# A change to a kernel

A Trainium2 kernel in Tile for eight cores. Each change is traced through the code before it is run; then its result is given, and at the end why.

## The reference

~~~python
import numpy as np
import jax
import jax.numpy as jnp
def _softmax(x, axis=-1):
    return jax.nn.softmax(x, axis=axis)
def _gelu(x):
    return jax.nn.gelu(x, approximate=True)
def _silu(x):
    return jax.nn.silu(x)
def _sigmoid(x):
    return jax.nn.sigmoid(x)
def _layernorm(x, axis=-1, eps=1e-05):
    m = jnp.mean(x, axis=axis, keepdims=True)
    v = jnp.var(x, axis=axis, keepdims=True)
    return (x - m) / jnp.sqrt(v + eps)
def _scatter_add(tgt, idx, src, axis=0):
    return tgt.at[idx].add(src)
def _segment_sum(src, seg, n):
    return jax.ops.segment_sum(src, seg, n)
kernel_name = 'mk_adaln_ffn_d1_seqx_r4_560e10'
def setup_float32(seed: int=0):
    np.random.seed(seed)
    _w = jnp.asarray
    def _rec_inputs():
        import jax
        import jax.numpy as jnp
        _rk = jax.random.key(0)
        x = 0.5 + 0.2887 * jax.random.normal(jax.random.fold_in(_rk, 1), (16, 256, 256), jnp.float32)
        _lenS = 256 - jax.random.randint(jax.random.fold_in(_rk, 7), (16,), 0, max(1, 256 // 4) + 1, jnp.int32)
        _lenS2 = 256 - jax.random.randint(jax.random.fold_in(_rk, 8), (16,), 0, max(1, 256 // 4) + 1, jnp.int32)
        condB_zX = jax.random.uniform(jax.random.fold_in(_rk, 11), (16,), jnp.float32, 0.0, 0.983423)
        condB_zY = jax.random.uniform(jax.random.fold_in(_rk, 12), (16,), jnp.float32, 0.0, 0.979075)
        condB_zR = jax.random.uniform(jax.random.fold_in(_rk, 13), (16,), jnp.float32, 0.0, 0.9968)
        return (x, condB_zX, condB_zY, condB_zR)
    x, condB_zX, condB_zY, condB_zR = _rec_inputs()
    def _L0_cond_setup():
        import jax, jax.numpy as jnp
        import numpy as np
        key = jax.random.key(0)
        k1, k2, k3, k4 = jax.random.split(key, 4)
        B, H, W = (64, 256, 256)
        return {'y': jax.random.uniform(k1, (B, H, W), dtype=jnp.float32), 'zX': jax.random.uniform(k2, (B, 1), dtype=jnp.float32), 'zY': jax.random.uniform(k3, (B, 1), dtype=jnp.float32), 'zR': jax.random.uniform(k4, (B, 1), dtype=jnp.float32), 'dx': 1, 'dy': 1}
    _L0_cond_all = _L0_cond_setup()
    _L0_cond_in = {k: v for k, v in _L0_cond_all.items() if k in ()}
    del _L0_cond_all
    def _L0_ffn_setup():
        import jax, jax.numpy as jnp
        import numpy as np
        S, B, H = (512, 1, 256)
        N_HEADS = 16
        HEAD_DIM = H // N_HEADS
        E, K, F = (8, 2, 512)
        EPS = 1e-05
        def layernorm(x, w, b):
            mu = jnp.mean(x, axis=-1, keepdims=True)
            var = jnp.mean(jnp.square(x - mu), axis=-1, keepdims=True)
            return (x - mu) * jax.lax.rsqrt(var + EPS) * w + b
        key = jax.random.key(0)
        ks = jax.random.split(key, 8)
        std = 0.02
        return {'x': jax.random.normal(ks[0], (S, B, H), dtype=jnp.float32), 'ln1_w': jnp.ones((H,), jnp.float32), 'ln1_b': jnp.zeros((H,), jnp.float32), 'in_proj_w': jax.random.normal(ks[1], (3 * H, H), jnp.float32) * std, 'in_proj_b': jnp.zeros((3 * H,), jnp.float32), 'out_proj_w': jax.random.normal(ks[2], (H, H), jnp.float32) * std, 'out_proj_b': jnp.zeros((H,), jnp.float32), 'ln2_w': jnp.ones((H,), jnp.float32), 'ln2_b': jnp.zeros((H,), jnp.float32), 'router_w': jax.random.normal(ks[3], (E, H), jnp.float32) * std, 'w1': jax.random.normal(ks[4], (E, H, F), jnp.float32) * std, 'w2': jax.random.normal(ks[5], (E, F, H), jnp.float32) * std}
    _L0_ffn_all = _L0_ffn_setup()
    _L0_ffn_in = {k: v for k, v in _L0_ffn_all.items() if k in ('ln1_w', 'ln1_b', 'in_proj_w', 'in_proj_b', 'out_proj_w', 'out_proj_b', 'ln2_w', 'ln2_b', 'router_w', 'w1', 'w2')}
    del _L0_ffn_all
    return {'x': x, 'condB_zX': condB_zX, 'condB_zY': condB_zY, 'condB_zR': condB_zR, 'L0_ffn_ln1_w': _L0_ffn_in['ln1_w'], 'L0_ffn_ln1_b': _L0_ffn_in['ln1_b'], 'L0_ffn_in_proj_w': _L0_ffn_in['in_proj_w'], 'L0_ffn_in_proj_b': _L0_ffn_in['in_proj_b'], 'L0_ffn_out_proj_w': _L0_ffn_in['out_proj_w'], 'L0_ffn_out_proj_b': _L0_ffn_in['out_proj_b'], 'L0_ffn_ln2_w': _L0_ffn_in['ln2_w'], 'L0_ffn_ln2_b': _L0_ffn_in['ln2_b'], 'L0_ffn_router_w': _L0_ffn_in['router_w'], 'L0_ffn_w1': _L0_ffn_in['w1'], 'L0_ffn_w2': _L0_ffn_in['w2']}
def reference_float32(x, condB_zX, condB_zY, condB_zR, L0_ffn_ln1_w, L0_ffn_ln1_b, L0_ffn_in_proj_w, L0_ffn_in_proj_b, L0_ffn_out_proj_w, L0_ffn_out_proj_b, L0_ffn_ln2_w, L0_ffn_ln2_b, L0_ffn_router_w, L0_ffn_w1, L0_ffn_w2):
    import jax
    import jax.numpy as jnp
    def _L0_cond_ref(y, zX, zY, zR, dx, dy):
        import jax, jax.numpy as jnp
        import numpy as np
        yp_x = jnp.pad(y, ((0, 0), (0, 0), (1, 1)), mode='reflect')
        lap_x = (yp_x[:, :, :-2] - 2.0 * y + yp_x[:, :, 2:]) / (dx * dx)
        yp_y = jnp.pad(y, ((0, 0), (1, 1), (0, 0)), mode='reflect')
        lap_y = (yp_y[:, :-2, :] - 2.0 * y + yp_y[:, 2:, :]) / (dy * dy)
        du_dt = zX[:, :, None] * lap_x + zY[:, :, None] * lap_y + zR[:, :, None] * y * (1.0 - y)
        return du_dt
    def _L0_ffn_ref(x, ln1_w, ln1_b, in_proj_w, in_proj_b, out_proj_w, out_proj_b, ln2_w, ln2_b, router_w, w1, w2):
        import jax, jax.numpy as jnp
        import numpy as np
        S, B, H = (512, 1, 256)
        N_HEADS = 16
        HEAD_DIM = H // N_HEADS
        E, K, F = (8, 2, 512)
        EPS = 1e-05
        def layernorm(x, w, b):
            mu = jnp.mean(x, axis=-1, keepdims=True)
            var = jnp.mean(jnp.square(x - mu), axis=-1, keepdims=True)
            return (x - mu) * jax.lax.rsqrt(var + EPS) * w + b
        s, b, h = x.shape
        hn = layernorm(x, ln1_w, ln1_b)
        qkv = hn @ in_proj_w.T + in_proj_b
        q, k, v = jnp.split(qkv, 3, axis=-1)
        q = q.reshape(s, b, N_HEADS, HEAD_DIM)
        k = k.reshape(s, b, N_HEADS, HEAD_DIM)
        v = v.reshape(s, b, N_HEADS, HEAD_DIM)
        scores = jnp.einsum('sbnd,tbnd->bnst', q, k) / np.sqrt(HEAD_DIM)
        causal = jnp.tril(jnp.ones((s, s), bool))
        scores = jnp.where(causal[None, None], scores, -jnp.inf)
        probs = jax.nn.softmax(scores, axis=-1)
        attn = jnp.einsum('bnst,tbnd->sbnd', probs, v).reshape(s, b, h)
        attn = attn @ out_proj_w.T + out_proj_b
        x1 = x + attn
        hn2 = layernorm(x1, ln2_w, ln2_b).reshape(s * b, h)
        logits = hn2 @ router_w.T
        rp = jax.nn.softmax(logits, axis=-1)
        topw, topi = jax.lax.top_k(rp, K)
        gates = jnp.sum(jax.nn.one_hot(topi, E, dtype=hn2.dtype) * topw[..., None], axis=1)
        hmid = jax.nn.gelu(jnp.einsum('th,ehf->tef', hn2, w1), approximate=False)
        y = jnp.einsum('tef,efh->th', hmid * gates[:, :, None], w2)
        return x1 + y.reshape(s, b, h)
    x = x + _L0_ffn_ref(_L0_cond_ref(x, condB_zX[:, None], condB_zY[:, None], condB_zR[:, None], 1, 1), L0_ffn_ln1_w, L0_ffn_ln1_b, L0_ffn_in_proj_w, L0_ffn_in_proj_b, L0_ffn_out_proj_w, L0_ffn_out_proj_b, L0_ffn_ln2_w, L0_ffn_ln2_b, L0_ffn_router_w, L0_ffn_w1, L0_ffn_w2)
    return x
_drawn_inputs = setup_float32
def setup_float32(seed=0):
    import zlib
    import numpy as np
    out = dict(_drawn_inputs(seed))
    spreads = {'L0_ffn_ln1_w': (1.0, 0.6),
     'L0_ffn_ln1_b': (0.0, 0.559),
     'L0_ffn_in_proj_b': (0.0, 0.1),
     'L0_ffn_out_proj_b': (0.0, 0.1),
     'L0_ffn_ln2_w': (1.0, 0.6),
     'L0_ffn_ln2_b': (0.0, 0.8)}
    factors = {}
    for name, (base, spread) in spreads.items():
        noise = np.random.default_rng([zlib.crc32(name.encode()), seed]).standard_normal(out[name].shape)
        drawn = base * np.exp(spread * noise) if base else spread * noise
        out[name] = jnp.asarray(drawn.astype(out[name].dtype))
    for name, factor in factors.items():
        out[name] = (out[name] * factor).astype(out[name].dtype)
    return out
def setup_inputs():
    return {k: jnp.asarray(v).astype(jnp.bfloat16) for k, v in setup_float32(0).items()}
def reference(**inputs):
    out = reference_float32(**{k: v.astype(jnp.float32) for k, v in inputs.items()})
    return jax.tree.map(lambda v: v.astype(jnp.bfloat16), out)
~~~

## The kernel

This version passes the check below. Parts that the changes do not touch are left out, as marked.

~~~python
# ... lines 1 to 3 stand in the diff
    PhysicalAddress,
    get_dma_mask_from_physical,
    logical_to_physical_core_id,
)
BF = mybir.dt.bfloat16
F32 = mybir.dt.float32
ACT = mybir.ActivationFunctionType
ALU = mybir.AluOpType
# ... lines 12 to 19 stand in the diff
    return ap.broadcast_to(shape)
class InOrder:
    engine_order = True
    def __init__(self, tc, engine):
        self.tc, self.engine = tc, engine
    def __getattr__(self, name):
        call = getattr(self.engine, name)
        if not self.engine_order:
            return call
        return lambda *a, **k: self.tc.keep_in_program_order(call(*a, **k))
def input_shard_spec():
    return {}
def kernel(tc, ins, outs):
    nc = tc.nc
    x = ins["x"]
    out = outs[0]
    w = {k[len("L0_ffn_"):]: v for k, v in ins.items() if k.startswith("L0_ffn_")}
    pid = nc.sync.partition_id()
    V, A, T = InOrder(tc, nc.vector), InOrder(tc, nc.scalar), InOrder(tc, nc.tensor)
    with (
        tc.sbuf_pool(name="const", bufs=1) as cp,
        tc.sbuf_pool(name="work", bufs=2) as wp,
        tc.sbuf_pool(name="hmid", bufs=6) as hp,
        tc.psum_pool(name="acc", bufs=1) as ap_,
        tc.psum_pool(name="ps", bufs=4) as pp,
    ):
        xs = cp.tile([128, 4, 256], BF, name="xs")
        halo = cp.tile([128, 2, 256], BF, name="halo")
        z3 = cp.tile([128, 3], BF, name="z3")
        buf = nc.dram_tensor("gathered", [16, 256, 256], BF)
        vecs = cp.tile([10, 128], BF, name="vecs")
        vecs2 = cp.tile([4, 128], BF, name="vecs2")
        bo_row = cp.tile([1, 256], BF, name="bo_row")
        win = cp.tile([128, 6, 256], BF, name="win")
        wo = cp.tile([128, 2, 256], BF, name="wo")
        rw = cp.tile([8, 256], BF, name="rw")
        w1 = cp.tile([128, 8, 2, 512], BF, name="w1")
        w2 = cp.tile([128, 8, 4, 256], BF, name="w2")
        def mm(*a, **k):
            return T.matmul(*a, **k)
        zero = cp.tile([128, 512], BF, name="zero")
        V.memset(zero[:], 0.0)
        def warm(n, out):
            for _ in range(n):
                mm(out, lhsT=zero[:, 0:128], rhs=zero[:, 0 : out.shape[1]], start=True, stop=True, skip_group_check=True)
        warm(12, pp.tile([128, 512], F32, name="idle", tag="ps")[:])
        for i, k in enumerate(("condB_zX", "condB_zY", "condB_zR")):
            nc.scalar.dma_start(out=z3[:, i : i + 1], in_=bc(ins[k][:].unsqueeze(1), 1, 8).unsqueeze(2))
        nc.sync.dma_start(
            out=xs[:].rearrange("p t f -> p (t f)"),
            in_=x[:, bass.ds(pid * 32, 32), :].rearrange("s (b t) f -> s b (t f)", t=4),
        )
        nc.scalar.dma_start(out=win[:], in_=w["in_proj_w"][:, :].rearrange("(a p) f -> p a f", p=128))
        nc.scalar.preload_act_table(ACT.Exp)
        V.memset(halo[:], 0.0)
        why = "pid is in range(8): the row is 32 pid - 1 or 32 pid + 32, reflected at the two ends"
        lo = nc.s_assert_within(pid * 32 + (pid == 0) * 2 - 1, 1, 223, skip_runtime_bounds_check_because=why)
        hi = nc.s_assert_within(pid * 32 + 32 - (pid == 7) * 2, 32, 254, skip_runtime_bounds_check_because=why)
        nc.sync.dma_start(out=halo[0:128:8, 0, :], in_=x[:, bass.ds(lo, 1), :].rearrange("s o f -> s (o f)"))
        nc.sync.dma_start(out=halo[7:128:8, 1, :], in_=x[:, bass.ds(hi, 1), :].rearrange("s o f -> s (o f)"))
        nc.sync.dma_start(out=wo[:], in_=w["out_proj_w"][:, :].rearrange("(a p) f -> p a f", p=128))
        for e in range(8):
            nc.sync.dma_start(out=w1[:, e], in_=w["w1"][e].rearrange("(k p) f -> p k f", p=128))
            nc.sync.dma_start(out=w2[:, e], in_=w["w2"][e].rearrange("(p c) h -> p c h", c=4))
        def msk(name, shape, pattern, cm, base=0, fill_in=1.0, op=ALU.is_equal, fill=0.0, dt=BF):
            t = cp.tile(shape, dt, name=name)
            nc.gpsimd.memset(t[:], fill_in)
            nc.gpsimd.affine_select(
                out=t[:], in_=t[:], pattern=pattern, compare_op=op, fill=fill, base=base, channel_multiplier=cm
            )
            return t
        ident = msk("ident", [128, 128], [[-1, 128]], 1)
        mask8 = cp.tile([128, 8], F32, name="mask8")
        nc.gpsimd.memset(mask8[:], 1.0)
        nc.gpsimd.affine_select(
            out=mask8[:], in_=mask8[:], pattern=[[-16, 8]], compare_op=ALU.is_ge, fill=0.0, base=0, channel_multiplier=1
        )
        nc.gpsimd.affine_select(
            out=mask8[:], in_=mask8[:], pattern=[[16, 8]], compare_op=ALU.is_ge, fill=0.0, base=15,
            channel_multiplier=-1,
# ... lines 100 to 103 left out
        nc.gpsimd.iota(ski[:], pattern=[[1, 16]], base=0, channel_multiplier=0, allow_small_or_imprecise_dtypes=True)
        sdn = msk("sdn", [128, 128], [[-1, 128]], 1, base=1)
        nc.gpsimd.affine_select(
            out=sdn[:], in_=sdn[:], pattern=[[0, 16], [1, 8]], compare_op=ALU.not_equal, fill=0.0, base=0,
            channel_multiplier=0,
        )
        sup = msk("sup", [128, 128], [[-1, 128]], 1, base=-1)
        nc.gpsimd.affine_select(
            out=sup[:], in_=sup[:], pattern=[[0, 16], [1, 8]], compare_op=ALU.not_equal, fill=0.0, base=-7,
            channel_multiplier=0,
        )
        ones1 = cp.tile([1, 128], BF, name="ones1")
        nc.gpsimd.memset(ones1[:], 1.0)
        nhalf = cp.tile([128, 2], F32, name="nhalf")
        nc.gpsimd.memset(nhalf[:], -0.5)
        r = 0
        for k in ("ln1_w", "ln1_b", "in_proj_b"):
            n = w[k].shape[0] // 128
            nc.gpsimd.dma_start(out=vecs[r : r + n, :], in_=w[k][:].rearrange("(a p) -> a p", p=128))
            r += n
        r = 0
        for k in ("ln2_w", "ln2_b"):
            nc.gpsimd.dma_start(out=vecs2[r : r + 2, :], in_=w[k][:].rearrange("(a p) -> a p", p=128))
            r += 2
        nc.gpsimd.dma_start(out=bo_row[:], in_=w["out_proj_b"][:].unsqueeze(0))
        nc.gpsimd.dma_start(out=rw[:], in_=w["router_w"][:, :])
        sqv = cp.tile([128, 1], F32, name="sqv")
        sqm = cp.tile([128, 8], F32, name="sqm")
        V.tensor_tensor(out=sqm[:], in0=sqc[:], in1=mask8[:], op=ALU.mult)
        V.reduce_sum(out=sqv[:], in_=sqm[:], axis=AX)
        caus1 = cp.tile([128, 16], BF, name="caus1")
        V.tensor_scalar(
            out=caus1[:], in0=ski[:], scalar1=sqv[:], scalar2=NEG, op0=ALU.is_gt, op1=ALU.mult
        )
        caus = cp.tile([128, 32, 16], BF, name="caus")
        V.tensor_copy(out=caus[:], in_=bc(caus1[:].unsqueeze(1), 1, 32))
        x2 = cp.tile([128, 4, 256], BF, name="x2")
        for h in range(2):
            A.activation(out=x2[:, 2 * h : 2 * h + 2, :], in_=xs[:, 2 * h : 2 * h + 2, :], func=ACT.Square)
        z32 = cp.tile([128, 3], F32, name="z32")
        V.tensor_copy(out=z32[:], in_=z3[:])
        zx, zy, zr = z32[:, 0:1], z32[:, 1:2], z32[:, 2:3]
        def diag(name, src, col, neg=False):
            t = cp.tile([128, 128], BF, name=name)
            if neg:
                V.tensor_scalar(out=t[:], in0=src[:], scalar1=col, scalar2=-1.0, op0=ALU.mult, op1=ALU.mult)
            else:
                V.tensor_scalar(out=t[:], in0=src[:], scalar1=col, scalar2=None, op0=ALU.mult)
            return t
        dcv = cp.tile([128, 4], F32, name="dcv")
        dcb = cp.tile([128, 1], BF, name="dcb")
        dy = diag("dy", ident, zy)
        V.tensor_tensor(out=dcv[:, 0:1], in0=zx, in1=zy, op=ALU.add)
        sdz = diag("sdz", sdn, zy)
        V.scalar_tensor_tensor(
            out=dcv[:, 1:2], in0=dcv[:, 0:1], scalar=-2.0, in1=zr, op0=ALU.mult, op1=ALU.add
        )
        dx = diag("dx", ident, zx)
        V.tensor_copy(out=dcb[:], in_=dcv[:, 1:2])
        drn = diag("drn", ident, zr, neg=True)
        V.tensor_copy(out=dcv[:, 2:3], in_=dcb[:])
        suz = diag("suz", sup, zy)
        V.tensor_tensor(out=dcv[:, 3:4], in0=dcv[:, 1:2], in1=dcv[:, 2:3], op=ALU.subtract)
        dch = diag("dch", ident, dcv[:, 2:3])
        dcl = diag("dcl", ident, dcv[:, 3:4])
        cols = cp.tile([128, 10], F32, name="cols")
        cols2 = cp.tile([128, 4], F32, name="cols2")
        def columns(dst, src, n):
            vp = pp.tile([128, 16], BF, name="vp", tag="ps")
            T.transpose(vp[:, 0:n], src[:], ident[0:n, 0:n])
            return lambda: V.tensor_copy(out=dst[:], in_=vp[:, 0:n])
        def acc(o, l, r_, start=False):
            mm(o, lhsT=l, rhs=r_, start=start, stop=True, skip_group_check=True)
        wT = cp.tile([128, 2, 768], BF, name="wT")
        def transposed_weights(part):
            tps = []
            for kc in range(2):
                tp = pp.tile([128, 3, 128], BF, name="tp", tag="ps")
                for j in range(3):
                    a = part * 3 + j
# ... lines 184 to 220 stand in the diff
                    out=rs[:, t : t + 1], in0=rs[:, t : t + 1], in1=nhalf[:, 0:1], op=ALU.pow
# ... lines 222 to 239 stand in the diff
            for t in range(GT):
                for kc in range(2):
                    T.transpose(
                        tp[kc][:, t * 128 : t * 128 + 128], hn[:, t, kc * 128 : kc * 128 + 128], ident[:]
# ... lines 244 to 251 stand in the diff
                sc, bi = cols[:, kc : kc + 1], cols[:, 2 + kc : 3 + kc]
                if kc == 0 and g == 0:
                    A.activation(out=o, in_=i, func=ACT.Identity, scale=sc, bias=bi)
                else:
# ... lines 256 to 266 stand in the diff
                    warm(n, ps[:])
                for kc in range(2):
                    o0 = which * 256 + hf * 128
                    mm(
                        ps[:], lhsT=wT[:, kc, o0 : o0 + 128], rhs=hnT[:, kc, :], start=(kc == 0), stop=(kc == 1),
                    )
                bias = cols[:, 4 + which * 2 + hf : 5 + which * 2 + hf]
                if which == 0 and hf == 1 and g == 0:
                    V.tensor_scalar(out=o[:, hf, :], in0=ps[:], scalar1=bias, scalar2=None, op0=ALU.add)
                elif which < 2:
                    A.activation(out=o[:, hf, :], in_=ps[:], func=ACT.Identity, bias=bias)
                else:
                    A.activation(
                        out=o[:, :, hf, :], in_=ps[:].rearrange("p (b s) -> p b s", s=16),
                        func=ACT.Identity, bias=bias,
                    )
            st_[g][("qT", "kT", "vT")[which]] = o
        def expand(dst, src, engines):
            later = []
            for h in range(8):
                o, m = dst[:, :, h, :], mask8[:, h : h + 1]
                if engines[h] == "v":
                    later.append(
                        lambda o=o, m=m: V.tensor_scalar(out=o, in0=src, scalar1=m, scalar2=None, op0=ALU.mult)
                    )
                elif engines[h] == "p":
                    nc.gpsimd.tensor_scalar(out=o, in0=src, scalar1=m, scalar2=None, op0=ALU.mult)
                else:
# ... lines 295 to 311 stand in the diff
                    acc(
                        S[:, b, hf, :], qx[:, hf * NB + b].rearrange("p h s -> p (h s)"),
                        kT[:, hf, b * 16 : b * 16 + 16],
# ... lines 315 to 354 stand in the diff
            for hp_ in range(2):
                for b in range(NB):
                    c0 = b * 32 + hp_ * 16
                    acc(
# ... lines 359 to 365 stand in the diff
                if hp_ == 0:
                    A.copy(out=o, in_=i)
                else:
# ... lines 369 to 380 stand in the diff
                sc, bi = cols2[:, kc : kc + 1], cols2[:, 2 + kc : 3 + kc]
                if kc == 0 and g:
                    A.activation(out=hT[:, kc, :], in_=tp[kc][:], func=ACT.Identity, scale=sc, bias=bi)
                else:
                    V.tensor_scalar(
                        out=hT[:, kc, :], in0=tp[kc][:], scalar1=sc, scalar2=bi, op0=ALU.mult, op1=ALU.add
# ... lines 387 to 392 stand in the diff
            for t in range(GT):
                for kc in range(2):
                    mm(
# ... lines 396 to 433 stand in the diff
                hT = st_[g]["hT"]
                ps = pp.tile([128, 4, 128], F32, name="w1p", tag="ps")
                for fc in range(4):
                    for kc in range(2):
                        mm(
                            ps[:, fc, :], lhsT=w1[:, e, kc, :].rearrange("p (m c) -> p c m", c=4)[:, fc, :],
                            rhs=hT[:, kc, cols_], start=(fc == 0 and kc == 0), stop=(kc == 1),
                            skip_group_check=True,
                        )
                hm = hp.tile([128, 4, 128], BF, name="hm")
# ... lines 444 to 457 stand in the diff
            for e in range(8):
                if e + ahead < 8:
                    first(e + ahead)
                second(e)
                yield
# ... lines 463 to 469 stand in the diff
        def emit(cc, t):
            land = lands[t]
            recv = cc.sems[t]
            for arm in tc.SwitchCoreId([mybir.EngineType.Pool, mybir.EngineType.SP], n=256):
                rank = arm.logical % 8
                first = arm.logical - rank
                def phys(lg):
                    return logical_to_physical_core_id(lg, arm.node_id_4, trn_type="TRN2")
                home = phys(first)
                to = PhysicalAddress.from_phys(home, node_id=arm.node_id_4)
                cc.remote_dma(
                    buf[:, rank * 32 : rank * 32 + 32, :].rearrange("s (b t) f -> t s b f", t=4)[t],
                    mine[t][:], remote_sem=recv, pid=to.pnc, routing_id=to.rid,
                    dma_engine_mask=get_dma_mask_from_physical(arm.pa.phys, home),
                )
                if rank == 0:
                    total = sum(
                        get_dma_mask_from_physical(phys(first + r), home).bit_count() for r in range(8)
# ... lines 488 to 511 stand in the diff
            for hpar in range(2):
                nc.gpsimd.tensor_copy(
                    out=wop[:, a, hpar, :].rearrange("o (g hf d) -> o g hf d", g=4, hf=2),
                    in_=wo[:, a, :].rearrange("o (hf g q d) -> o q g hf d", hf=2, g=4, q=2)[:, hpar],
                )
        woT = cp.tile([128, 2, 256], BF, name="woT")
        tp = pp.tile([128, 2, 256], BF, name="tp", tag="ps")
        for hpar in range(2):
            for a in range(2):
                T.transpose(tp[:, hpar, a * 128 : a * 128 + 128], wop[:, a, hpar, :], ident[:])
        A.copy(out=woT[:], in_=tp[:])
        rT = cp.tile([128, 2, 8], BF, name="rT")
        tp = pp.tile([128, 2, 8], BF, name="tp", tag="ps")
# ... lines 525 to 548 stand in the diff
        less_max(1)
# ... lines 550 to 590 stand in the diff
~~~

## The check

Each version is built for the chip and then run in the instruction-level simulator with its race detector on. The run must end, and the outputs must be finite and agree with the reference within bounds. A version can fail by a data race, a semaphore race, a deadlock, NaN or inf, wrong values, a read of memory that it has not written, or a refusal by the build. The simulator fills memory that was never written with NaN and refuses most reads of bytes that still belong to an earlier tile. Tile gives a tile its slot at its first write; tiles of one tag take their slots in the order in which the code first writes them, while other ready work may be reordered; a deadlock over slots is found when the kernel is built. The race detector takes semaphore waits and drains, with what follows from them, as order. Queue order serves between TensorE's matmuls and transposes, except in the row-tile case below; on another engine it does not order a compute instruction's write after an earlier compute instruction's read, whatever the distance. It also counts as data races, when nothing orders them, two engines on one PSUM bank and 32-partition quadrant, reads included; two matmuls from different row tiles of one tiling mode into one bank and quadrant; and two Pool instructions in which different Q7 cores both read or both write the same 16 partitions, the cores being counted from each operand's start partition. A wait on an engine's compute instruction covers its earlier compute instructions. Most reads of SBUF or PSUM bytes last written under another tensor's name are refused, padding included.

## Change 1, to the kernel above

~~~diff
--- before.py
+++ after.py
@@ -1,3 +1,4 @@
+import itertools
 import concourse.bass as bass
 from concourse import mybir
 from concourse.libnrt import (
@@ -12,8 +13,7 @@
 AX = mybir.AxisListType.X
 NEG = -1.0e30
 EPS = 1e-5
-GT = 2
-NG = 4 // GT
+GROUPS = ((0,), (1,), (2, 3))
 def bc(ap, axis, n):
     shape = list(ap.shape)
     shape[axis] = n
@@ -184,37 +184,38 @@
                     T.transpose(tp[:, j, :], win[:, a, kc * 128 : kc * 128 + 128], ident[:])
                 tps.append(tp)
             for kc in range(2):
-                (V.tensor_copy if part else A.copy)(
+                (V.tensor_copy if part and kc else A.copy)(
                     out=wT[:, kc, part * 384 : part * 384 + 384], in_=tps[kc][:].rearrange("p j f -> p (j f)")
                 )
-        X = [ap_.tile([128, 256], F32, name=f"X{t}") for t in range(4)]
+        X = [ap_.tile([128, 1, 256], F32, name=f"X{t}") for t in range(2)]
+        X.append(ap_.tile([128, 2, 256], F32, name="X23"))
+        Y = ap_.tile([128, 256], F32, name="Y")
+        def Xt(t):
+            return X[min(t, 2)][:, max(t - 2, 0), :]
         def cond(t):
-            Xn, xt = X[t], xs[:, t, :]
+            Xn, xt = Xt(t), xs[:, t, :]
             below = (sdz, xs[:, 3, :]) if t == 0 else (dy, xs[:, t - 1, :])
             above = (suz, xs[:, 0, :]) if t == 3 else (dy, xs[:, t + 1, :])
-            acc(Xn[:], below[0][:], below[1], start=True)
-            acc(Xn[:], above[0][:], above[1])
+            acc(Xn, below[0][:], below[1], start=True)
+            acc(Xn, above[0][:], above[1])
             acc(Xn[:, 1:256], dx[:], xs[:, t, 0:255])
             acc(Xn[:, 0:255], dx[:], xs[:, t, 1:256])
             acc(Xn[:, 0:256:255], dx[:], xs[:, t, 1:255:253])
-            acc(Xn[:], drn[:], x2[:, t, :])
-            acc(Xn[:], dch[:], xt)
-            acc(Xn[:], dcl[:], xt)
+            acc(Xn, drn[:], x2[:, t, :])
+            acc(Xn, dch[:], xt)
+            acc(Xn, dcl[:], xt)
             if t == 0:
-                acc(Xn[:], dy[:], halo[:, 0, :])
+                acc(Xn, dy[:], halo[:, 0, :])
             if t == 3:
-                acc(Xn[:], dy[:], halo[:, 1, :])
-        def Xt(t):
-            return X[t][:]
-        N = GT * 128
-        NB = GT * 8
-        st_ = [dict() for _ in range(NG)]
+                acc(Xn, dy[:], halo[:, 1, :])
+        st_ = [dict() for _ in GROUPS]
         def norm_stats(g, name):
-            st = wp.tile([128, GT, 6], F32, name=name + "st")
-            mv = wp.tile([128, GT, 2], F32, name=name + "mv")
-            rs = wp.tile([128, GT], F32, name=name + "rs")
+            GT = len(GROUPS[g])
+            st = wp.tile([128, GT, 6], F32, name=name + "st" + str(GT))
+            mv = wp.tile([128, GT, 2], F32, name=name + "mv" + str(GT))
+            rs = wp.tile([128, GT], F32, name=name + "rs" + str(GT))
             for t in range(GT):
-                V.bn_stats(out=st[:, t, :], in_=Xt(g * GT + t))
+                V.bn_stats(out=st[:, t, :], in_=Xt(GROUPS[g][t]))
                 V.bn_aggr(out=mv[:, t, :], in_=st[:, t, :])
                 V.tensor_scalar(out=rs[:, t : t + 1], in0=mv[:, t, 1:2], scalar1=EPS, scalar2=None, op0=ALU.add)
                 nc.gpsimd.tensor_tensor(
@@ -222,18 +223,21 @@
                 )
             st_[g][name + "mv"], st_[g][name + "rs"] = mv, rs
         def norm_T(g, name):
+            GT = len(GROUPS[g])
+            N = GT * 128
             mv, rs = st_[g][name + "mv"], st_[g][name + "rs"]
-            nm = wp.tile([128, 1], F32, name=name + "nm")
-            hn = wp.tile([128, GT, 256], BF, name=name + "hn")
-            V.scalar_tensor_tensor(
-                out=nm[:], in0=mv[:, 0, 0:1], scalar=-1.0, in1=rs[:, 0:1], op0=ALU.mult, op1=ALU.mult
-            )
-            A.activation(
-                out=hn[:, 0, :], in_=Xt(g * GT), func=ACT.Identity, scale=rs[:, 0:1], bias=nm[:]
-            )
-            for t in range(1, GT):
+            hn = wp.tile([128, GT, 256], BF, name=f"{name}hn{GT}")
+            if GT > 1:
+                nm = wp.tile([128, 1], F32, name=name + "nm")
+                V.scalar_tensor_tensor(
+                    out=nm[:], in0=mv[:, 0, 0:1], scalar=-1.0, in1=rs[:, 0:1], op0=ALU.mult, op1=ALU.mult
+                )
+                A.activation(
+                    out=hn[:, 0, :], in_=Xt(GROUPS[g][0]), func=ACT.Identity, scale=rs[:, 0:1], bias=nm[:]
+                )
+            for t in range(GT - 1, GT):
                 V.tensor_scalar(
-                    out=hn[:, t, :], in0=Xt(g * GT + t), scalar1=mv[:, t, 0:1], scalar2=rs[:, t : t + 1],
+                    out=hn[:, t, :], in0=Xt(GROUPS[g][t]), scalar1=mv[:, t, 0:1], scalar2=rs[:, t : t + 1],
                     op0=ALU.subtract, op1=ALU.mult,
                 )
             tp = [pp.tile([128, N], BF, name=name + "tp", tag="ps") for _ in range(2)]
@@ -244,8 +248,10 @@
                     )
             st_[g][name + "tp"] = tp
         def front_T(g):
+            GT = len(GROUPS[g])
+            N = GT * 128
             tp = st_[g]["atp"]
-            hnT = wp.tile([128, 2, N], BF, name="hnT")
+            hnT = wp.tile([128, 2, N], BF, name=f"hnT{GT}")
             for kc in range(2):
                 o = hnT[:, kc, :].rearrange("p (t b s) -> p t b s", t=GT, b=8)
                 i = tp[kc][:].rearrange("p (t s b) -> p t b s", t=GT, b=8)
@@ -256,11 +262,13 @@
                     V.tensor_scalar(out=o, in0=i, scalar1=sc, scalar2=bi, op0=ALU.mult, op1=ALU.add)
             st_[g]["hnT"] = hnT
         def project(g, which, n=0):
+            GT = len(GROUPS[g])
+            N, NB = GT * 128, GT * 8
             hnT = st_[g]["hnT"]
             if which < 2:
-                o = wp.tile([128, 2, N], BF, name="qk"[which] + "T")
+                o = wp.tile([128, 2, N], BF, name="qk"[which] + "T" + str(GT))
             else:
-                o = wp.tile([128, NB, 2, 16], BF, name="vT")
+                o = wp.tile([128, NB, 2, 16], BF, name=f"vT{GT}")
             for hf in range(2):
                 ps = pp.tile([128, N], F32, name="qkv", tag="ps")
                 if hf == 0:
@@ -295,17 +303,23 @@
                     A.activation(out=o, in_=src, func=ACT.Copy, scale=m)
             return later
         def queries_x(g):
-            qx = wp.tile([128, 2 * NB, 8, 16], BF, name="qx")
+            GT = len(GROUPS[g])
+            NB = GT * 8
+            qx = wp.tile([128, 2 * NB, 8, 16], BF, name=f"qx{GT}")
             st_[g]["qx"] = qx
             return expand(
-                qx, st_[g]["qT"][:].rearrange("p f (b s) -> p (f b) s", s=16), "avvvvvvv" if g == 0 else "avvvvvpp"
+                qx, st_[g]["qT"][:].rearrange("p f (b s) -> p (f b) s", s=16), ("avvvvvvv", "avvvvvpp", "avvvvvpp")[g]
             )
         def scores_mask(g, n):
+            GT = len(GROUPS[g])
+            NB = GT * 8
             S = pp.tile([128, NB, 2, 16], F32, name="S", tag="ps")
             warm(n, S[:].rearrange("p b f k -> p (b f k)"))
             acc(S[:], ident[:], caus[:, 0 : 2 * NB, :].rearrange("p (b f) k -> p b f k", f=2), start=True)
             st_[g]["S"] = S
         def scores(g):
+            GT = len(GROUPS[g])
+            NB = GT * 8
             qx, kT, S = st_[g]["qx"], st_[g]["kT"], st_[g]["S"]
             for b in range(NB):
                 for hf in range(2):
@@ -315,40 +329,52 @@
                     )
             st_[g]["Sv"] = S[:].rearrange("p b f k -> p (b f) k")
         def values(g):
-            vn = wp.tile([128, 2 * N], BF, name="vn")
+            GT = len(GROUPS[g])
+            N = GT * 128
+            vn = wp.tile([128, 2 * N], BF, name=f"vn{GT}")
             V.transpose(out=vn[:], in_=st_[g]["vT"][:].rearrange("p b f s -> p (b f s)"))
             st_[g]["vn"] = vn
         def values_x(g):
-            vx = wp.tile([128, 2 * NB, 8, 16], BF, name="vx")
+            GT = len(GROUPS[g])
+            NB = GT * 8
+            vx = wp.tile([128, 2 * NB, 8, 16], BF, name=f"vx{GT}")
             st_[g]["vx"] = vx
-            return expand(vx, st_[g]["vn"][:].rearrange("p (c d) -> p c d", d=16), "avvvappp" if g == 0 else "vvvvpppp")
+            return expand(vx, st_[g]["vn"][:].rearrange("p (c d) -> p c d", d=16), ("avvvavpp", "vvvvvvpp", "vvvvvvpp")[g])
         def less_max(g):
+            GT = len(GROUPS[g])
+            NB = GT * 8
             Sv = st_[g]["Sv"]
-            nmx = wp.tile([128, 2 * NB], BF, name="nmx")
+            nmx = wp.tile([128, 2 * NB], BF, name=f"nmx{GT}")
             V.tensor_reduce(out=nmx[:], in_=Sv, axis=AX, op=ALU.max, negate=True)
             acc(Sv, ident[:], bc(nmx[:].unsqueeze(2), 2, 16))
         def exps(g):
-            pe = wp.tile([128, 2 * NB, 16], BF, name="pe")
+            GT = len(GROUPS[g])
+            NB = GT * 8
+            pe = wp.tile([128, 2 * NB, 16], BF, name=f"pe{GT}")
             A.activation(out=pe[:], in_=st_[g]["Sv"], func=ACT.Exp, scale=0.25)
             st_[g]["pe"] = pe
         def probs(g, between):
+            GT = len(GROUPS[g])
+            N, NB = GT * 128, GT * 8
             pe = st_[g]["pe"]
             between = iter(between)
-            sm = wp.tile([128, 2 * NB], F32, name="sm")
+            sm = wp.tile([128, 2 * NB], F32, name=f"sm{GT}")
             V.reduce_sum(out=sm[:], in_=pe[:], axis=AX)
             next(between, int)()
-            rc = wp.tile([128, 2 * NB], BF, name="rc")
+            rc = wp.tile([128, 2 * NB], BF, name=f"rc{GT}")
             with nc.allow_low_precision("the probabilities are rounded to bf16 for the matmul"):
                 V.reciprocal(out=rc[:], in_=sm[:])
             next(between, int)()
-            pn = wp.tile([128, 2 * NB, 16], BF, name="pn")
+            pn = wp.tile([128, 2 * NB, 16], BF, name=f"pn{GT}")
             V.tensor_tensor(out=pn[:], in0=pe[:], in1=bc(rc[:].unsqueeze(2), 2, 16), op=ALU.mult)
             for f in between:
                 f()
-            pT = wp.tile([128, 2 * N], BF, name="pT")
+            pT = wp.tile([128, 2 * N], BF, name=f"pT{GT}")
             V.transpose(out=pT[:], in_=pn[:].rearrange("p c k -> p (c k)"))
             st_[g]["pT"] = pT
         def attend(g, n=0):
+            GT = len(GROUPS[g])
+            N, NB = GT * 128, GT * 8
             pT, vx = st_[g]["pT"], st_[g]["vx"]
             po = [pp.tile([128, N], F32, name="po", tag="ps") for _ in range(2)]
             warm(n, po[0][:])
@@ -359,7 +385,7 @@
                         po[hp_][:, b * 16 : b * 16 + 16], vx[:, b * 2 + hp_].rearrange("p h d -> p (h d)"),
                         pT[:, c0 : c0 + 16], start=(b == 0),
                     )
-            aT = wp.tile([128, 2, N], BF, name="aT")
+            aT = wp.tile([128, 2, N], BF, name=f"aT{GT}")
             for hp_ in range(2):
                 o = aT[:, hp_, :].rearrange("p (t s b) -> p t b s", t=GT, b=8)
                 i = po[hp_][:].rearrange("p (t b s) -> p t b s", t=GT, b=8)
@@ -369,12 +395,15 @@
                     V.tensor_copy(out=o, in_=i)
             st_[g]["aT"] = aT
         def out_proj(g):
+            GT = len(GROUPS[g])
             aT = st_[g]["aT"]
             for t in range(GT):
                 for hp_ in range(2):
-                    acc(Xt(g * GT + t), aT[:, hp_, t * 128 : t * 128 + 128], woT[:, hp_, :])
-                acc(Xt(g * GT + t), ones1[:], bo_row[:])
+                    acc(Xt(GROUPS[g][t]), aT[:, hp_, t * 128 : t * 128 + 128], woT[:, hp_, :])
+                acc(Xt(GROUPS[g][t]), ones1[:], bo_row[:])
         def ffn_T(g):
+            GT = len(GROUPS[g])
+            N = GT * 128
             tp = st_[g]["ftp"]
             hT = cp.tile([128, 2, N], BF, name=f"h2T{g}")
             for kc in range(2):
@@ -387,6 +416,7 @@
                     )
             st_[g]["hT"] = hT
         def route(g, between=(), ahead=None):
+            GT = len(GROUPS[g])
             between = iter(between)
             hT = st_[g]["hT"]
             lg = pp.tile([128, GT, 8], F32, name="lg", tag="ps")
@@ -396,38 +426,40 @@
                         lg[:, t, :], lhsT=hT[:, kc, t * 128 : t * 128 + 128], rhs=rT[:, kc, :],
                         start=(t == 0 and kc == 0), stop=(kc == 1), skip_group_check=True,
                     )
-            top = wp.tile([128, GT, 8], F32, name="top")
-            ld = wp.tile([128, GT, 8], F32, name="ld")
-            ge = wp.tile([128, GT, 8], F32, name="ge")
+            top = wp.tile([128, GT, 8], F32, name=f"top{GT}")
+            ld = wp.tile([128, GT, 8], F32, name=f"ld{GT}")
+            ge = wp.tile([128, GT, 8], F32, name=f"ge{GT}")
             for t in range(GT):
                 V.max(out=top[:, t, :], in_=lg[:, t, :])
             V.tensor_tensor(out=ld[:], in0=lg[:], in1=bc(top[:, :, 0:1], 2, 8), op=ALU.subtract)
             if ahead:
                 ahead()
-            th = wp.tile([128, GT, 8], F32, name="th")
+            th = wp.tile([128, GT, 8], F32, name=f"th{GT}")
             A.activation(out=th[:], in_=ld[:], func=ACT.Tanh, scale=0.5)
             V.tensor_tensor(out=ge[:], in0=lg[:], in1=bc(top[:, :, 1:2], 2, 8), op=ALU.is_ge)
-            de = wp.tile([128, GT, 8], F32, name="de")
+            de = wp.tile([128, GT, 8], F32, name=f"de{GT}")
             next(between, int)()
             V.tensor_scalar(out=de[:], in0=th[:], scalar1=-1.0, scalar2=1.0, op0=ALU.mult, op1=ALU.add)
             next(between, int)()
             V.reciprocal(out=de[:], in_=de[:])
-            ex = wp.tile([128, GT, 8], F32, name="ex")
+            ex = wp.tile([128, GT, 8], F32, name=f"ex{GT}")
             V.scalar_tensor_tensor(
                 out=ex[:], in0=th[:], scalar=1.0, in1=de[:], op0=ALU.add, op1=ALU.mult
             )
-            es = wp.tile([128, GT], F32, name="es")
+            es = wp.tile([128, GT], F32, name=f"es{GT}")
             next(between, int)()
             V.reduce_sum(out=es[:], in_=ex[:], axis=AX)
-            er = wp.tile([128, GT], F32, name="er")
+            er = wp.tile([128, GT], F32, name=f"er{GT}")
             next(between, int)()
             V.reciprocal(out=er[:], in_=es[:])
             V.tensor_tensor(out=ge[:], in0=ge[:], in1=ex[:], op=ALU.mult)
             gt = cp.tile([128, GT, 8], F32, name=f"gt{g}")
             V.tensor_tensor(out=gt[:], in0=ge[:], in1=bc(er[:].unsqueeze(2), 2, 8), op=ALU.mult)
             st_[g]["gt"] = gt
+            for f in between:
+                f()
         def ffn(t):
-            g, tt = divmod(t, GT)
+            g, tt = min(t, 2), max(t - 2, 0)
             cols_ = slice(tt * 128, tt * 128 + 128)
             hms = {}
             def first(e):
@@ -444,14 +476,14 @@
                 A.activation(out=hm[:], in_=ps[:], func=ACT.Gelu)
                 hms[e] = hm
             def second(e):
-                y, gt = X[g * GT + e % 2], st_[g]["gt"]
+                y, gt = Y[:] if e % 2 else X[0][:, 0, :], st_[g]["gt"]
                 for fc in range(4):
-                    acc(y[:], hms[e][:, fc, :], w2[:, e, fc, :], start=(fc == 0))
+                    acc(y, hms[e][:, fc, :], w2[:, e, fc, :], start=(fc == 0))
                 V.scalar_tensor_tensor(
-                    out=mine[t][:] if e == 7 else xr[t][:], in0=y[:], scalar=gt[:, tt, e : e + 1], in1=xr[t][:],
+                    out=mine[t][:] if e == 7 else xr[t][:], in0=y, scalar=gt[:, tt, e : e + 1], in1=xr[t][:],
                     op0=ALU.mult, op1=ALU.add,
                 )
-            ahead = 2
+            ahead = 5 if t == 1 else 2
             for e in range(ahead):
                 first(e)
                 yield
@@ -463,7 +495,7 @@
         xr = [cp.tile([128, 256], F32, name=f"xr{t}") for t in range(4)]
         mine = [cp.tile([128, 256], BF, name=f"mine{t}") for t in range(4)]
         def residual(g):
-            for t in reversed(range(g * GT, g * GT + GT)):
+            for t in reversed(GROUPS[g]):
                 V.tensor_tensor(out=xr[t][:], in0=Xt(t), in1=xs[:, t, :], op=ALU.add)
         def tile_rows(d, t):
             return d.rearrange("s (rb t) f -> t (s rb) f", t=4)[t]
@@ -488,24 +520,31 @@
                     )
                     cc.wait_inc(recv, total, acquire=[land])
                     nc.sync.dma_start(out=tile_rows(out[:, :, :], t), in_=land)
+        def table(f):
+            tc.keep_in_program_order(nc.scalar.preload_act_table(f))
         cond(0)
+        norm_stats(0, "a")
+        transposed_weights(0)
         cond(1)
-        transposed_weights(0)
-        norm_stats(0, "a")
-        cols_copy = columns(cols, vecs, 10)
-        cols_copy()
+        norm_T(0, "a")
+        columns(cols, vecs, 10)()
         transposed_weights(1)
-        cond(2)
-        norm_T(0, "a")
-        cond(3)
         front_T(0)
         project(0, 0)
         norm_stats(1, "a")
+        project(0, 1)
         for f in queries_x(0):
             f()
-        project(0, 1)
         project(0, 2)
-        scores_mask(0, 4)
+        cond(2)
+        scores_mask(0, 0)
+        scores(0)
+        values(0)
+        norm_T(1, "a")
+        less_max(0)
+        vx0 = values_x(0)
+        exps(0)
+        cond(3)
         columns(cols2, vecs2, 4)()
         wop = cp.tile([128, 2, 2, 128], BF, name="wop")
         for a in range(2):
@@ -525,24 +564,18 @@
         for kc in range(2):
             T.transpose(tp[:, kc, :], rw[:, kc * 128 : kc * 128 + 128], ident[0:8, 0:8])
         A.copy(out=rT[:], in_=tp[:])
-        scores(0)
-        values(0)
-        norm_T(1, "a")
-        less_max(0)
-        vx0 = values_x(0)
-        exps(0)
         front_T(1)
-        project(1, 0, 6)
+        project(1, 0)
+        probs(0, vx0)
         project(1, 1)
-        probs(0, vx0)
         qx1 = queries_x(1)
         project(1, 2)
-        for f in qx1[:4]:
+        for f in qx1[:3]:
             f()
-        attend(0, 6)
-        scores_mask(1, 2)
-        for f in qx1[4:]:
+        attend(0, 2)
+        for f in qx1[3:]:
             f()
+        scores_mask(1, 0)
         out_proj(0)
         scores(1)
         norm_stats(0, "f")
@@ -550,41 +583,71 @@
         norm_T(0, "f")
         residual(0)
         exps(1)
-        tc.keep_in_program_order(nc.scalar.preload_act_table(ACT.Gelu))
+        table(ACT.Gelu)
         ffn_T(0)
         values(1)
         def ffn_group(g):
-            for t in range(g * GT, g * GT + GT):
+            for t in GROUPS[g]:
                 yield from ffn(t)
                 emit(cc, t)
         def run(it, n=100):
             for _ in range(n):
                 if next(it, it) is it:
                     break
-        it = ffn_group(0)
+        lands = [tile_rows(buf[:, :, :], t) for t in range(4)]
+        it = itertools.chain(ffn_group(0), ffn_group(1))
         def step():
             run(it, 1)
         vx1 = values_x(1)
         route(0, vx1, step)
         step()
         step()
+        probs(1, [step, step])
+        norm_stats(2, "a")
         step()
-        probs(1, [step, step])
-        V.engine_order = A.engine_order = T.engine_order = False
-        lands = [tile_rows(buf[:, :, :], t) for t in range(4)]
+        attend(1)
+        norm_T(2, "a")
+        step()
+        out_proj(1)
+        norm_stats(1, "f")
+        front_T(2)
+        project(2, 0)
+        step()
+        norm_T(1, "f")
+        residual(1)
+        project(2, 1)
+        qx2 = queries_x(2)
         with tc.collective(replica_groups=[list(range(8))], shared_outs=lands, sems=4) as cc:
             step()
-            attend(1)
-            step()
-            out_proj(1)
-            step()
-            norm_stats(1, "f")
-            step()
-            norm_T(1, "f")
-            residual(1)
-            step()
             ffn_T(1)
+            for f in qx2:
+                f()
+            project(2, 2)
+            scores_mask(2, 0)
             step()
             route(1)
+            scores(2)
+            run(it, 5)
+            less_max(2)
+            table(ACT.Exp)
+            exps(2)
+            table(ACT.Gelu)
+            values(2)
+            vx2 = values_x(2)
+            step()
+            probs(2, vx2)
+            step()
+            attend(2)
+            step()
+            out_proj(2)
+            norm_stats(2, "f")
+            step()
+            step()
+            norm_T(2, "f")
+            residual(2)
+            step()
+            ffn_T(2)
+            step()
+            route(2)
             run(it)
-            run(ffn_group(1))
+            run(ffn_group(2))
~~~

### Trace

1. Diff, in order.
 - Imports: `itertools` added. `GT`, `NG` go; `GROUPS = ((0,), (1,), (2, 3))` comes.
 - `transposed_weights`: evacuation engine changes for part 1, kc 0.
 - PSUM "acc" pool: X0 and X1 `[128, 1, 256]`, X23 `[128, 2, 256]`, a new `Y`. `Xt`, `cond` and the accumulation targets follow.
 - `norm_stats` to `route`: per-group `GT`, `N`, `NB`; work tags gain a width suffix; `nm` exists only for GT 2.
 - `expand` engine strings change. `route` drains `between` at its end.
 - `ffn`: group from `min(t, 2)`, `y` is `Y` or X0, `ahead` is 5 for t = 1.
 - Main sequence: three groups reordered, one chained iterator, two more table loads, and `engine_order = False` is removed.

2. PSUM count. X0 and X1 are 1024 B each, padded to one bank. X23 is 2·256·4 = 2048 B, exactly one bank. Y takes one. That makes 4, plus 4 for "ps", so 8 of 8 banks. No space refusal arises there.

3. Indices of `Xt`. t = 0 gives `X[0][:, 0, :]`, t = 1 gives `X[1][:, 0, :]`, t = 2 gives `X[2][:, 0, :]`, and t = 3 gives `X[2][:, 1, :]`. Each is a `[128, 256]` view, so `Xn[:, 1:256]` and `Xn[:, 0:256:255]` remain legal slices of at most 256 fp32 columns.

4. X2 and X3 now share one bank on all four quadrants. What happens to the written-bits?
 - `cond(2)` begins with `acc(Xn, below[0][:], below[1], start=True)`. It clears the bank's bits, writes columns 0..255 and sets their bits. The next matmuls have `start=False` and add. After `dcl`, columns 0..255 hold the full du/dt of row 2.
 - `cond(3)` runs later, after `exps(0)`, and begins with the same line, so again `start=True`, now on columns 256..511. The Trainium skill's PSUM page states that a `first_mm` matmul clears the bits (not the data) over the whole 2 KiB bank on the quadrants written, whichever bytes it writes. Output is 128 partitions, so all four quadrants are cleared. Columns 0..255 keep their data with clear bits; columns 256..511 get theirs set.
 - The helper passes it unaltered: `mm(o, lhsT=l, rhs=r_, start=start, stop=True, skip_group_check=True)`. The skipped group check leaves no evident objection.

5. Does anything later depend on the bits of columns 0..255? `norm_stats(2, "a")` and `norm_T(2, "a")` only read data, which is intact, so attention for group 2 starts from the right values. Then `out_proj(2)` runs `acc(Xt(GROUPS[g][t]), aT[:, hp_, ...], woT[:, hp_, :])` with no start.
 - t index 0 (row 2), hp_ = 0: the bits are clear, so the product overwrites du/dt and sets the bits. hp_ = 1 adds, and the bias row adds. X2 ends as attention plus bias, without the residual input.
 - t index 1 (row 3): the bits are set, so all three add. X3 is right.

6. Could another matmul set the bits of columns 0..255 between `cond(3)` and `out_proj(2)`? The writers of X23 printed are `cond(2)`, `cond(3)` and `out_proj(2)`. `second` writes Y and X0. `warm` writes "ps" tiles. VectorE and ScalarE reads do not alter bits. T is an `InOrder` wrapper, and `cond(2)` precedes `cond(3)` in the code, so the clear comes after row 2's sums. Nothing restores the bits.

7. Is the loss visible? `residual(2)` gives `xr[2] = Xt(2) + xs[:, 2]`, and `norm_stats(2, "f")` normalises the same truncated X2. du/dt is a Laplacian of noise with spread about 0.29, scaled by coefficients up to near 1, so its size is several tenths. It vanishes from a quarter of the output rows, and the layernorm, router and FFN inputs of those rows change as well. All values stay finite: the overwritten data is real.

8. Contrast with other shared banks: `po` uses `start=(b == 0)`, `lg` uses `start=(t == 0 and kc == 0)`, and `w1p` uses `start=(fc == 0 and kc == 0)`: one clear per bank. X0, X1 and Y hold one range each, so their starts harm nobody.

9. Would something stop the run earlier? Iterator count first, because `emit` needs `cc`. Steps before the `with`: `ahead` 1, two more 3, `probs(1, ...)` 5, then 6, 7, 8. Inside: 9, then 10. ffn(0) yields 2 + 8 = 10 times, so `emit(cc, 0)` first runs in `run(it, 5)`, when `cc` exists. The third advance is the first to call `second` and comes after `route(0)` has set `gt`.

10. hm slots. For t = 1, `first(e + 5)` is issued before `second(e)`; tiles e..e+5 are 6, and "hmid" has `bufs=6`. At e = 0 the seven earlier steps have retired all of t = 0's tiles, `second(7)` of t = 0 preceding `first(0)` of t = 1. `run(it, 5)` performs exactly first(0)..first(4), before which `ffn_T(1)` and `route(1)` are issued. The slots suffice.

11. "ps" slots. A tight stretch is `norm_T(1, "a")`: two `atp` tiles live across `vp`, the `woT` tile and the `rT` tile. S(0) is finished by `exps(0)`, so two slots circulate. Even if the `rT` tile waits for the first `atp` tile, `front_T(1)` on VectorE frees it without depending on `rT`. `norm_T(1, "f")` likewise leaves two slots for `project(2, 1)` before `ffn_T(1)`. No cycle appears.

12. `second` overwrites X0 on even e. X0's last readers are `norm_T(0, "f")` and `residual(0)`, both issued before the first step, and Tile tracks tile accesses. X1 and X23 are no longer FFN targets, so groups 1 and 2 are not disturbed.

13. SBUF growth. The extra GT 1 tags add chiefly qx1 and vx1, 2·16·128·2 B each, which is 8 KiB over two buffers, 16 KiB together; the others add about 512 B–1 KiB per buffer. The printed large constants are 16 KiB each for `w1` and `w2`, so the sum appears far below the limit, though omitted lines prevent a total.

14. Weighing. The clear of X2's bits by `cond(3)` is certain on every schedule that keeps TensorE order, raises no error, and alters a quarter of the rows by amounts on the scale of the data. No race, deadlock, unwritten read or refusal was found ahead of it. The forecast is finite but wrong values.

Verdict before the run: it gives wrong values (chance of passing: 4 in 100).

### Result

The version gave wrong values.

~~~text
AssertionError: relative error 4.447825e-01 > 2e-2
assert 0.44478247982724817 < 0.02
~~~

## Trying a fix

Steps 4 and 5 found it: the `start=True` of `cond(3)` clears row 2's bits in X23, and `out_proj(2)` overwrites its sums. That puts the relative error at 4.447825e-01, against the bound of 2e-2. Only `cond(2)` may clear this bank.

~~~diff
--- before.py
+++ after.py
@@ -197,5 +197,5 @@
             below = (sdz, xs[:, 3, :]) if t == 0 else (dy, xs[:, t - 1, :])
             above = (suz, xs[:, 0, :]) if t == 3 else (dy, xs[:, t + 1, :])
-            acc(Xn, below[0][:], below[1], start=True)
+            acc(Xn, below[0][:], below[1], start=(t < 3))
             acc(Xn, above[0][:], above[1])
             acc(Xn[:, 1:256], dx[:], xs[:, t, 0:255])
~~~

`cond(2)` clears the whole bank and sets only columns 0 to 255, so the first matmul of `cond(3)` finds clear bits and overwrites, and `out_proj(2)` then adds to both rows. The patch relies on `cond(2)` preceding `cond(3)`, which the code order and the ordered `T` give. No tile, bank or slot is added. The remaining risk is a second value fault that the large error hid. Chance of passing: 92 in 100.

The patched version passed the check.

The pass confirms the cause: clearing the bank once, in `cond(2)`, brings the relative error within 2e-2. It is a cure, since row 2's bits survive until `out_proj(2)` adds. It adds no order and gives up no part of the change, but `cond(3)` now depends on `cond(2)` coming first. The printed code shows no other place to mend. The patched version was not run on a chip.

## Why change 1 failed

The rule that decides the case is on the Trainium skill's PSUM page: a starting matmul clears the written-bits of the whole 2 KiB bank on the quadrants it writes. Before the change `X` was four tiles, each padded to its own bank, so no row's start in `cond` could reach another row's bits. By the page's measurements on silicon, a chip would give the same wrong sums with no error.

The trace in hindsight. The forecast was right, by the real cause. Steps 4 and 5 decided it.

Step 10 is false in "At e = 0 the seven earlier steps have retired all of t = 0's tiles": five steps, `first(0)` to `first(4)`, precede, as the step itself says later; the slot conclusion stands.

Step 11's "No cycle appears" and step 13's space sum were partial, the latter resting on left-out lines. The failing run settles both: that version built and ran to the comparison. The patched version allocates the same tiles and passed. Step 13's "512 B–1 KiB per buffer" is too high: the other GT 1 work tiles take at most 512 B each, such as `hnT1` with 2·128·2 B. The counts of 8 banks, 10 yields and 6 `hm` tiles recompute correctly.

To carry over. When separate accumulators are merged into one PSUM bank, find every starting matmul in that bank and check that none that writes a shared quadrant falls between another column range's first sum and its later additions without start.
